# Attention stage: softmax-denominator matmuls gathered at the end of each query block, with a new semaphore and a re-spread of the row-maximum pieces

A Trainium2 kernel in raw Bass, reviewed for correctness before it was run.

## The reference

~~~python
import numpy as np
import jax
import jax.numpy as jnp
def _softmax(x, axis=-1):
    return jax.nn.softmax(x, axis=axis)
def _gelu(x):
    return jax.nn.gelu(x, approximate=True)
def _silu(x):
    return jax.nn.silu(x)
def _sigmoid(x):
    return jax.nn.sigmoid(x)
def _layernorm(x, axis=-1, eps=1e-05):
    m = jnp.mean(x, axis=axis, keepdims=True)
    v = jnp.var(x, axis=axis, keepdims=True)
    return (x - m) / jnp.sqrt(v + eps)
def _scatter_add(tgt, idx, src, axis=0):
    return tgt.at[idx].add(src)
def _segment_sum(src, seg, n):
    return jax.ops.segment_sum(src, seg, n)
kernel_name = 'mk_prb_d1_jaxref_r4_622d3a'
def setup_inputs(seed: int=0):
    np.random.seed(seed)
    _w = jnp.asarray
    def _L0_attn_setup():
        import jax, jax.numpy as jnp
        import numpy as np
        N_HEAD = 16
        N_KV = 4
        N_EMBD = 512
        HEAD_DIM = N_EMBD // N_HEAD
        GROUP = N_HEAD // N_KV
        key = jax.random.key(seed)
        ks = jax.random.split(key, 5)
        B, S = (2, 512)
        scale = 0.02
        return {'x': jax.random.normal(ks[0], (B, S, N_EMBD), dtype=jnp.float32), 'Wq': jax.random.normal(ks[1], (N_EMBD, N_EMBD), dtype=jnp.float32) * scale, 'Wk': jax.random.normal(ks[2], (N_EMBD, N_EMBD // GROUP), dtype=jnp.float32) * scale, 'Wv': jax.random.normal(ks[3], (N_EMBD, N_EMBD // GROUP), dtype=jnp.float32) * scale, 'Wo': jax.random.normal(ks[4], (N_EMBD, N_EMBD), dtype=jnp.float32) * scale}
    _L0_attn_in = _L0_attn_setup()
    def _L0_ffn_setup():
        import jax, jax.numpy as jnp
        import numpy as np
        B, S, H = (1, 256, 512)
        I = 352
        E = 32
        K = 6
        G = 8
        TG = 3
        NSH = 2
        SCALE = 16.0
        C = 96
        def _moe_forward(x3, gate_w, w_gate_up, w_down, ws_gate_up, ws_down):
            b, s, h = x3.shape
            x = x3.reshape(-1, h)
            T = x.shape[0]
            logits = x @ gate_w.T
            grouped = logits.reshape(T, G, E // G)
            group_scores = jnp.max(grouped, axis=-1)
            _, group_idx = jax.lax.top_k(group_scores, TG)
            group_keep = jnp.zeros((T, G), bool).at[jnp.arange(T)[:, None], group_idx].set(True)
            masked = jnp.where(group_keep[..., None], grouped, 0.0)
            scores = masked.reshape(T, E)
            probs = jax.nn.softmax(scores.astype(jnp.float32), axis=-1)
            topk_w, topk_idx = jax.lax.top_k(probs, K)
            topk_w = topk_w * SCALE
            flat_e = topk_idx.reshape(-1)
            tok_idx = jnp.repeat(jnp.arange(T), K)
            oh = jax.nn.one_hot(flat_e, E, dtype=jnp.int32)
            pos = jnp.take_along_axis(jnp.cumsum(oh, axis=0) - 1, flat_e[:, None], axis=1)[:, 0]
            valid = pos < C
            slot = jnp.where(valid, flat_e * C + pos, E * C)
            buf = jnp.zeros((E * C + 1, h), x.dtype).at[slot].set(x[tok_idx])
            xb = buf[:E * C].reshape(E, C, h)
            gu = jnp.einsum('ech,ehf->ecf', xb, w_gate_up)
            g, u = jnp.split(gu, 2, axis=-1)
            act = jax.nn.silu(g) * u
            yb = jnp.einsum('eci,eih->ech', act, w_down)
            yflat = jnp.concatenate([yb.reshape(E * C, h), jnp.zeros((1, h), yb.dtype)], axis=0)
            y_pairs = yflat[slot].reshape(T, K, h)
            out = jnp.einsum('tk,tkh->th', topk_w.astype(x.dtype), y_pairs)
            gu_s = x @ ws_gate_up
            gs, us = jnp.split(gu_s, 2, axis=-1)
            out = out + jax.nn.silu(gs) * us @ ws_down
            return out.reshape(b, s, h)
        key = jax.random.key(seed)
        ks = jax.random.split(key, 6)
        s = 0.02
        return {'hidden_states': jax.random.normal(ks[0], (B, S, H), jnp.float32), 'gate_w': jax.random.normal(ks[1], (E, H), jnp.float32) * s, 'w_gate_up': jax.random.normal(ks[2], (E, H, 2 * I), jnp.float32) * s, 'w_down': jax.random.normal(ks[3], (E, I, H), jnp.float32) * s, 'ws_gate_up': jax.random.normal(ks[4], (H, 2 * I * NSH), jnp.float32) * s, 'ws_down': jax.random.normal(ks[5], (I * NSH, H), jnp.float32) * s}
    _L0_ffn_in = _L0_ffn_setup()
    _d = {'L0_attn_x': _L0_attn_in['x'], 'L0_attn_Wq': _L0_attn_in['Wq'], 'L0_attn_Wk': _L0_attn_in['Wk'], 'L0_attn_Wv': _L0_attn_in['Wv'], 'L0_attn_Wo': _L0_attn_in['Wo'], 'L0_ffn_gate_w': _L0_ffn_in['gate_w'], 'L0_ffn_w_gate_up': _L0_ffn_in['w_gate_up'], 'L0_ffn_w_down': _L0_ffn_in['w_down'], 'L0_ffn_ws_gate_up': _L0_ffn_in['ws_gate_up'], 'L0_ffn_ws_down': _L0_ffn_in['ws_down']}
    _x0 = _d['L0_attn_x']
    _d['L0_attn_x'] = jax.random.normal(jax.random.fold_in(jax.random.key(seed), 1), (4, 2048, 512), dtype=_x0.dtype)
    del _x0
    return _d
def reference(L0_attn_x, L0_attn_Wq, L0_attn_Wk, L0_attn_Wv, L0_attn_Wo, L0_ffn_gate_w, L0_ffn_w_gate_up, L0_ffn_w_down, L0_ffn_ws_gate_up, L0_ffn_ws_down):
    def _L0_attn_ref(x, Wq, Wk, Wv, Wo):
        import jax, jax.numpy as jnp
        import numpy as np
        N_HEAD = 16
        N_KV = 4
        N_EMBD = 512
        HEAD_DIM = N_EMBD // N_HEAD
        GROUP = N_HEAD // N_KV
        B, S, _ = x.shape
        scale = HEAD_DIM ** (-0.5)
        q = (x @ Wq).reshape(B, S, N_KV, GROUP, HEAD_DIM)
        k = (x @ Wk).reshape(B, S, N_KV, HEAD_DIM)
        v = (x @ Wv).reshape(B, S, N_KV, HEAD_DIM)
        scores = jnp.einsum('bqkgd,bskd->bkgqs', q, k) * scale
        causal = jnp.triu(jnp.ones((S, S), dtype=bool), k=1)
        scores = jnp.where(causal, jnp.finfo(scores.dtype).min, scores)
        attn = jax.nn.softmax(scores, axis=-1)
        out = jnp.einsum('bkgqs,bskd->bqkgd', attn, v)
        out = out.reshape(B, S, N_EMBD)
        return out @ Wo
    def _L0_ffn_ref(hidden_states, gate_w, w_gate_up, w_down, ws_gate_up, ws_down):
        import jax, jax.numpy as jnp
        import numpy as np
        B, S, H = (1, 256, 512)
        I = 352
        E = 32
        K = 6
        G = 8
        TG = 3
        NSH = 2
        SCALE = 16.0
        C = 96
        def _moe_forward(x3, gate_w, w_gate_up, w_down, ws_gate_up, ws_down):
            b, s, h = x3.shape
            x = x3.reshape(-1, h)
            T = x.shape[0]
            logits = x @ gate_w.T
            grouped = logits.reshape(T, G, E // G)
            group_scores = jnp.max(grouped, axis=-1)
            _, group_idx = jax.lax.top_k(group_scores, TG)
            group_keep = jnp.zeros((T, G), bool).at[jnp.arange(T)[:, None], group_idx].set(True)
            masked = jnp.where(group_keep[..., None], grouped, 0.0)
            scores = masked.reshape(T, E)
            probs = jax.nn.softmax(scores.astype(jnp.float32), axis=-1)
            topk_w, topk_idx = jax.lax.top_k(probs, K)
            topk_w = topk_w * SCALE
            flat_e = topk_idx.reshape(-1)
            tok_idx = jnp.repeat(jnp.arange(T), K)
            oh = jax.nn.one_hot(flat_e, E, dtype=jnp.int32)
            pos = jnp.take_along_axis(jnp.cumsum(oh, axis=0) - 1, flat_e[:, None], axis=1)[:, 0]
            valid = pos < C
            slot = jnp.where(valid, flat_e * C + pos, E * C)
            buf = jnp.zeros((E * C + 1, h), x.dtype).at[slot].set(x[tok_idx])
            xb = buf[:E * C].reshape(E, C, h)
            gu = jnp.einsum('ech,ehf->ecf', xb, w_gate_up)
            g, u = jnp.split(gu, 2, axis=-1)
            act = jax.nn.silu(g) * u
            yb = jnp.einsum('eci,eih->ech', act, w_down)
            yflat = jnp.concatenate([yb.reshape(E * C, h), jnp.zeros((1, h), yb.dtype)], axis=0)
            y_pairs = yflat[slot].reshape(T, K, h)
            out = jnp.einsum('tk,tkh->th', topk_w.astype(x.dtype), y_pairs)
            gu_s = x @ ws_gate_up
            gs, us = jnp.split(gu_s, 2, axis=-1)
            out = out + jax.nn.silu(gs) * us @ ws_down
            return out.reshape(b, s, h)
        return _moe_forward(hidden_states, gate_w, w_gate_up, w_down, ws_gate_up, ws_down)
    x = L0_attn_x
    xn = _layernorm(x, axis=-1)
    x = x + _L0_attn_ref(xn, L0_attn_Wq, L0_attn_Wk, L0_attn_Wv, L0_attn_Wo) + _L0_ffn_ref(xn, L0_ffn_gate_w, L0_ffn_w_gate_up, L0_ffn_w_down, L0_ffn_ws_gate_up, L0_ffn_ws_down)
    return x
_drawn_inputs = setup_inputs
def setup_inputs(seed=0):
    import zlib
    import numpy as np
    out = dict(_drawn_inputs(seed))
    spreads = {}
    factors = {'L0_attn_Wq': 8.0,
     'L0_attn_Wk': 8.0,
     'L0_attn_Wv': 4.237,
     'L0_attn_Wo': 4.354,
     'L0_ffn_gate_w': 5.536,
     'L0_ffn_w_gate_up': 4.155,
     'L0_ffn_w_down': 4.193,
     'L0_ffn_ws_gate_up': 3.367,
     'L0_ffn_ws_down': 3.372}
    for name, (base, spread) in spreads.items():
        noise = np.random.default_rng([zlib.crc32(name.encode()), seed]).standard_normal(out[name].shape)
        drawn = base * np.exp(spread * noise) if base else spread * noise
        out[name] = jnp.asarray(drawn.astype(out[name].dtype))
    for name, factor in factors.items():
        out[name] = (out[name] * factor).astype(out[name].dtype)
    return out
~~~

## The kernel before

This version passed the check below.

Parts that the change does not touch are left out, as marked.

~~~python
from collections import deque
from contextlib import ExitStack
import concourse.bass as bass
from concourse import mybir
ALU = mybir.AluOpType
ACT = mybir.ActivationFunctionType
AX = mybir.AxisListType
F32 = mybir.dt.float32
F32R = mybir.dt.float32r
BF16 = mybir.dt.bfloat16
U32 = mybir.dt.uint32
ds = bass.ds
P = 128
B, S, D = 4, 2048, 512
T = B * S
NH, NKV, HD = 16, 4, 32
GROUP = NH // NKV
KC = D // P
CH = 512
NT = CH // P
NC = T // CH
JC = S // CH
SCALE = HD ** -0.5
EPS = 1e-5
E, TOPK, NG, TG, CAP, I = 32, 6, 8, 3, 96, 352
GE = E // NG
ROUTE_SCALE = 16.0
ISH = 2 * I
FM = (ISH + P - 1) // P
FT = ISH - (FM - 1) * P
NOSLOT = 100000.0
IC = (I + P - 1) // P
IT = I - (IC - 1) * P
NKT = S // P
BG = B * NKV
NEG = -1.0e30
LOWEST = -3.0e38
C_Q, C_K, C_V, C_GU = 0, D, D + P, D + 2 * P
WCOL = C_GU + 2 * ISH
R3 = 3 * HD
R = 3
MROW = GROUP * NKT
NQ = 4
WEXP = KC * 2 * I
WDN = (I + P - 1) // P * D
def carried(nc, ctx):
    def sb(name, shape, dt=F32):
        return ctx.enter_context(nc.sbuf_tensor(name, shape, dt))
    def sem(name):
        return ctx.enter_context(nc.semaphore(name))
# ... lines 51 to 102 left out
def gather_rows(nc, t, car, n):
    nc.gpsimd.indirect_dma_start(car["xb"][n % NQ], None, t["xn"],
                                 bass.IndirectOffsetOnAxis(ap=car["ids"][:, n, 0:1], axis=0),
                                 bounds_check=T + CAP - 1, oob_is_err=True).then_inc(car["x_in"][n % NQ], 16)
def scatter_rows(nc, t, car, ysb, n):
    nc.gpsimd.indirect_dma_start(t["base"], bass.IndirectOffsetOnAxis(ap=car["ids"][:, n, 0:1], axis=0),
                                 ysb[n % NQ][:], None, bounds_check=T + CAP - 1, oob_is_err=True,
                                 compute_op=ALU.add).then_inc(car["y_out"], 16)
def stage_a(nc, t, car):
    ctx = ExitStack()
    with ctx:
        def sb(name, shape, dt=F32):
            return ctx.enter_context(nc.sbuf_tensor(name, shape, dt))
        def ps(name, shape):
            return ctx.enter_context(nc.psum_tensor(name, shape, F32))
        def sem(name):
            return ctx.enter_context(nc.semaphore(name))
# ... lines 120 to 169 left out
        ACCB = 3
# ... lines 171 to 221 left out
        NACC = NKV + 3 + 2 * FM - 1
        FIRST_F = NKV + 3
# ... lines 224 to 229 left out
        NEAR = 2 * KC
# ... lines 231 to 234 left out
        NPC = len(pieces)
        stg = [y_sb[:, i, :] for i in range(NT)] + [v_f[:], sil[:], h_sb[:], v_t[:].rearrange("p t d -> p (t d)")]
        NST = len(stg)
        LATE = NPC - FM
# ... lines 239 to 356 left out
        def _(act):
# ... lines 358 to 368 left out
            def xhi(c):
                for k in range(KC):
                    act.wait_ge(xt_done, c * KC + k + 1)
                    nc.scalar.activation(x_hi[:, k, :], xtp[:, k % 2, :], ACT.Copy).then_inc(xhi_done, 1)
            def body(c, nxt, begin=False):
                def high(i):
                    act.wait_ge(acc_done, c * NACC + i + 3)
# ... lines 376 to 423 left out
        def _(dve):
            N_CHAIN = 20
# ... lines 426 to 430 left out
            V = nc.vector
# ... lines 432 to 493 left out
            wlo(range(NEAR, LATE))
            def body(c, nxt, begin=False):
                count[0] = 0
                def low(i):
# ... lines 498 to 581 left out
                def entries():
# ... lines 583 to 585 left out
                    dve.wait_ge(tab_out, c * (16 * NT * TOPK))
                    V.tensor_copy(slot[:], slk[:])
                    V.tensor_copy(pay[:, :, :, 0], tokf[:].unsqueeze(2).to_broadcast([P, NT, TOPK]))
                    link(V.tensor_scalar(pay[:, :, :, 1].bitcast(F32), v8[:, :, 0:TOPK], ROUTE_SCALE, None,
                                         ALU.mult), c)
                    V.tensor_scalar(tokf[:], tokf[:], float(CH), None, ALU.add).then_inc(slots_done, 1)
                low(4)
                if not nxt:
                    positions()
                    entries()
# ... lines 596 to 613 left out
                for i in range(NT):
                    if nxt and i == 2:
                        xlo(c + 1, (2, 3))
                    dve.wait_ge(y_done, c * NT + i + 1)
                    V.tensor_tensor(y_sb[:, i, :], yp[:, i % 2, :], y_sb[:, i, :], ALU.add).then_inc(ysb_done, 1)
                if nxt:
                    assert count[0] == N_CHAIN, count
            body(0, True, True)
            with dve.Fori(0, NC - 2) as c:
                body(c + 1, True)
            body(NC - 1, False)
        @block.tensor
        def _(pe):
            M = nc.tensor.matmul
            def transposes(c, ks=range(KC)):
                pe.wait_ge(ln_done, c * NT + NT)
                for k in ks:
                    if not isinstance(c, int) or c * KC + k >= 2:
                        pe.wait_ge(xlo_done, c * KC + k - 1)
                    for i in range(NT):
# ... lines 634 to 636 left out
            def product(c, i, col, width):
# ... lines 638 to 643 left out
                last.then_inc(acc_done, 1)
            def released(c, i):
                j = i - ACCB
                if j < 0:
# ... lines 648 to 656 left out
            def gate(c):
                for k in range(KC):
                    if k == KC - 1:
                        M(acc[0:E, 0, :], gw[:, k, 0:E], x_lo[:, k, :], start=False, stop=False)
                    last = M(acc[0:2 * E, 0, :], gw[:, k, :], x_hi[:, k, :], start=(k == 0), stop=(k == KC - 1))
                    if k < KC - 1:
                        M(acc[0:E, 0, :], gw[:, k, 0:E], x_lo[:, k, :], start=False, stop=False)
                last.then_inc(acc_done, 1)
            def body(c, nxt):
                pe.wait_ge(xlo_done, c * KC + KC)
                for i, col in enumerate([C_GU, C_V] + [C_Q + g * P for g in range(NKV)] + [C_K]):
                    released(c, i)
                    if i == 0:
                        pe.wait_ge(g_lo_done, 1)
# ... lines 671 to 688 left out
                for n in range(2 * FM - 1):
                    if n == (6 if nxt else 0):
# ... lines 691 to 699 left out
                        last.then_inc(pos_psum, 1)
                    released(c, FIRST_F + n)
                    pe.wait_ge(w_lo_done, split_by(C_GU + n * P))
                    product(c, FIRST_F + n, C_GU + n * P, P)
# ... lines 704 to 707 left out
                for i in range(NT):
                    if nxt and i == 2:
                        transposes(c + 1, (2, 3))
                    pe.wait_ge(ysb_done, c * NT + i + 1)
                    n = 0
                    for m in range(FM):
                        if i == 0 and m == FM - 1:
                            pe.wait_ge(hlo_done, c * FM + FM)
                        terms = ((h_hi, d_hi), (h_lo, d_hi), (h_hi, d_lo))
                        if m == FM - 1:
                            terms = ((h_hi, d_hi), (h_hi, d_lo))
                        for h, w in terms:
                            last = M(yp[:, i % 2, :], h[:, m, i * P:(i + 1) * P], w[:, m, :],
                                     start=(n == 0), stop=(m == FM - 1 and w is d_lo))
                            n += 1
                    last.then_inc(y_done, 1)
            pe.wait_ge(cst_in, 48)
            transposes(0)
            pe.wait_ge(init_v, 7)
            with pe.Fori(0, NC - 1) as c:
                body(c, True)
            body(NC - 1, False)
def maxima_pieces():
    pieces = []
    for qt in range(NKT):
        for h in range(GROUP):
            n = (qt + 1) * P
            for j in range((n + CH - 1) // CH):
                k0, w = j * CH, min(CH, n - j * CH)
                if w == P and j:
                    k0, w = k0 - P, 2 * P
                d = n - P - k0
                pieces.append((h, qt, j, k0, max(w, 2 * P), w, d if n - k0 == w else None))
    return pieces
def attention_steps():
    steps = [(j, kt, kt - JC * j) for j in range(JC) for kt in range(JC * (j + 1))]
    return [(j, kt, r if r >= 0 else -1) for j, kt, r in steps]
AHEAD = 20
PIECES_OF_PAIR = (7, 6, 7, 9, 8, 8, 7, 9, 8, 8, 12, 6, 8, 10, 8, 7, 9, 8, 8, 7)
def behind_scores(k):
    n, u = PIECES_OF_PAIR[k // 2], 2 * GROUP
    upto = [0] + [min(((x + 1) * n + u // 2) // u, n) for x in range(u)]
    upto[u] = n
    half = k % 2 * GROUP
    return [upto[x + 1] - upto[x] for x in range(half, half + GROUP)]
def maxima_by_step():
    first = [0]
    for x in range(2 * len(PIECES_OF_PAIR)):
        first.append(first[-1] + sum(behind_scores((x - AHEAD) % (2 * len(PIECES_OF_PAIR)))))
    assert first[-1] == len(maxima_pieces())
    return first
def block_ends():
    return [max(n for n, piece in enumerate(maxima_pieces()) if piece[1] // NT == c) for c in range(JC)]
def negate_block(dve, att, mred, c):
    n = c % JC
    V = dve
    neg, negt, mx = att["neg"], att["negt"], att["mx"]
    dve.wait_ge(att["mred_done"], mred)
    V.tensor_reduce(neg[:, c % 2, 0:GROUP * NT].rearrange("p (h q) -> p h q", q=NT),
                    mx[:].rearrange("p (h q) j -> p h q j", q=NKT)[:, :, n * NT:(n + 1) * NT, :], AX.X,
                    ALU.max, negate=True).then_inc(att["neg_done"], 1)
    dve.wait_ge(att["neg_done"], c + 1)
    if c >= 2:
# ... lines 771 to 780 left out
def carried_to_b(nc, ctx, car):
    def sb(name, shape, dt=F32):
        return ctx.enter_context(nc.sbuf_tensor(name, shape, dt))
    def sem(name):
        return ctx.enter_context(nc.semaphore(name))
# ... lines 786 to 799 left out
def stage_m(nc, t, car, att):
    ctx = ExitStack()
    with ctx:
        def sb(name, shape, dt=F32):
            return ctx.enter_context(nc.sbuf_tensor(name, shape, dt))
        def ps(name, shape):
            return ctx.enter_context(nc.psum_tensor(name, shape, F32))
        def sem(name):
            return ctx.enter_context(nc.semaphore(name))
# ... lines 809 to 836 left out
        NM = maxima_by_step()[AHEAD]
        ends = [n for n in block_ends() if n < NM]
        LAST = E - 2
# ... lines 840 to 843 left out
        LEAD = 2
# ... lines 845 to 875 left out
        def _(act):
# ... lines 877 to 887 left out
            for n in range(E):
# ... lines 889 to 892 left out
                for c, end in enumerate(ends):
                    if n and end in quota(n - 1):
                        maxima_row(act, att, 0, c)
                if n < E - 1:
# ... lines 897 to 899 left out
        def _(dve):
            V = nc.vector
# ... lines 902 to 940 left out
        def _(pe):
            M, TR = nc.tensor.matmul, nc.tensor.transpose
            def piece(n):
                h, qt, j, k0, w, wr, d = pieces[n]
                if h == 0 and j == 0 and qt % NT == 0:
                    pe.wait_ge(qk_in[0][qt // NT], 96)
                if n >= R:
                    pe.wait_ge(mred_done, n + 1)
                M(mps[:, n % R, 0:w], qst[0][0:R3, qt // NT, h, qt % NT * P:(qt % NT + 1) * P], kst[0][0:R3, k0:k0 + w],
                  start=True, stop=True).then_inc(m_done, 1)
            def rows(n):
                q = n % NQ
# ... lines 953 to 1002 left out
def stage_b(nc, t, car, att):
    ctx = ExitStack()
    with ctx:
        def sb(name, shape, dt=F32):
            return ctx.enter_context(nc.sbuf_tensor(name, shape, dt))
        def ps(name, shape):
            return ctx.enter_context(nc.psum_tensor(name, shape, F32))
        def sem(name):
            return ctx.enter_context(nc.semaphore(name))
        def two(name, shape, dt=F32):
            return [sb(f"{name}{p}", shape, dt) for p in range(2)]
        LAG = 2
        RP, HELD = 14, 7
        qst, kst, vst, mx, bias = (att[n] for n in ("qst", "kst", "vst", "mx", "bias"))
        psum2, num, den, rden, out, ident = (car[n] for n in ("psum2", "num", "den", "rden", "out", "ident"))
        prb = sb("prb", [P, RP, 2, CH])
        ones = sb("ones_b", [P, HD])
        wo = sb("wo", [P, KC, D])
        EL = GROUP * CH // P
        dsm = two("dsm", [P, EL])
        rsm = two("rsm", [P, EL])
        C0 = 24
        third_sum = sb("third_sum", [P, 2, 2, CH])
        sums = [*psum2, [third_sum[:, q] for q in range(2)]]
        NB = 7
        banks = ps("banks", [P, NB, CH])
        ops = ps("ops", [P, CH])
        init_v = sem("init_b")
        qk_in, v_in, c_in, m_done, mred_done = (
            att[n] for n in ("qk_in", "v_in", "c_in", "m_done", "mred_done"))
        att_out, att_done, den_done = (car[n] for n in ("att_out", "att_done", "den_done"))
        den_out = sem("den_out")
        dsm_in = sem("dsm_in")
        rsm_done = sem("rsm_done")
        rec_out = sem("rec_out")
        rden_in = sem("rden_in")
        s_done = sem("s_done")
        exp_done = sem("exp_done")
        sel_done = sem("sel_done")
        pv_done = sem("pv_done")
        add_done = sem("add_done")
        ones_done = sem("ones_done")
        num_done = sem("num_done")
        steps = attention_steps()
        NK = len(steps)
        NU = GROUP * NK
        fours = [n for n, (j, kt, r) in enumerate(steps) if r < 0 and kt % 4 == 0]
        NF = len(fours)
        ADDS = 6
        END = BG - 1
        def direct(bg, gi):
            return bg == END and fours[gi] >= NK - AHEAD + 4
        def added(bg, gi, n):
            fewer = sum(2 for g in range(gi) if direct(bg, g))
            return ADDS * (bg * NF + gi) - fewer + n
        INVERTED, SCALED = LAG + 5, LAG + 8
        diag = [n for n, (j, kt, r) in enumerate(steps) if r >= 0]
        lasts = [n for n, (j, kt, r) in enumerate(steps) if r == 3]
        def third(f, pr):
            return f + 4 + pr if f + 4 in diag else f + 3
        def fourth(f, pr):
            return f + 6 + pr if f + 4 in diag else f + 4
        def slot(bg, k, pr):
            return (2 * (NK * bg + k) + pr) % RP
        def fours_of(j):
            return [gi for gi, f in enumerate(fours) if steps[f][0] == j]
        def opened_at(bg, j):
            taken = [fours[gi] + 3 for gi in fours_of(j) if direct(bg, gi)]
            return min(taken + [lasts[j] - 3])
        pieces = maxima_pieces()
        NM = len(pieces)
        ends = block_ends()
        first = maxima_by_step()
        def maxima(bg, k):
            if k >= NK - AHEAD:
                x = k - (NK - AHEAD)
                return [(bg + 1, n) for n in range(first[x], first[x + 1])] if bg < END else []
            x = k + AHEAD
            return [(bg, n) for n in range(first[x], first[x + 1])]
        def bank_table():
            scored = deque((n, "free", 0) for n in range(R))
            reduced = deque((n, "free", 0) for n in range(R, NB))
            held, table = [], {}
            def take(ring, item, kind, count):
                table[item] = ring.popleft()
                if item[0] == "sums":
                    bg, j = item[1:]
                    held.append((GROUP * (NK * bg + lasts[j] + LAG + 1) + 3, (table[item][0], kind, count)))
                else:
                    ring.append((table[item][0], kind, count))
            def outputs(bg, k):
                j = steps[k][0]
                if k == opened_at(bg, j):
                    take(reduced if bg < END or scored else last_ring, ("sums", bg, j), "taken", bg * JC + j + 2)
            last_ring = deque()
            for bg in range(BG):
                for k in range(NK):
                    todo = maxima(bg, k)
                    if bg == END and not todo and scored:
                        last_ring.extend(reduced)
                        last_ring.extend(scored)
# ... lines 1104 to 1106 left out
                    for h in range(GROUP):
                        for wait, entry in list(held):
                            if wait <= GROUP * (NK * bg + k) + h:
                                held.remove((wait, entry))
                                (reduced if scored else last_ring).append(entry)
                        take(scored or last_ring, ("score", bg, GROUP * k + h), "scored",
                             bg * NU + GROUP * k + h + 1 + R)
                        for g, n in todo[sum(count[:h]):sum(count[:h + 1])]:
                            take(reduced, ("piece", g, n), "reduced", g * NM + n + 1 + R)
                    if k % 2:
                        for x in (k - 1 - LAG, k - LAG):
                            if bg or x >= 0:
                                outputs(bg + x // NK, x % NK)
            for x in (NK - 2, NK - 1):
                outputs(END, x)
            return table
# ... lines 1123 to 1127 left out
        def _(sp):
# ... lines 1129 to 1170 left out
            for i in range(BG // 2 - 1):
                for p in range(2):
                    blocks(i, p)
                    for c in range(JC):
                        sp.wait_ge(s_done, (2 * i + p) * NU + GROUP * (lasts[-2] + 1 + NT * (c + 1)))
                        load_qk(sp, t, att, i + 1, p, c)
                    sp.wait_ge(pv_done, (2 * i + p) * NK + NK + 8)
                    load_v(sp, t, att, i + 1, p)
            sp.dma_start(wo[:], t["w_o"].rearrange("(k p) n -> p k n", p=P)).then_inc(car["wo_in"], 16)
# ... lines 1180 to 1185 left out
        def _(pool):
# ... lines 1187 to 1190 left out
            def group(bg, prev):
                for k in range(NK):
                    if not prev and k == 8:
                        pool.wait_ge(att["ey_done"], E)
                        pool.wait_ge(car["y_out"], 16 * (E - 1))
                        scatter_rows(nc, t, car, att["ysb"], E - 1)
                    if steps[k][2] >= 0:
                        q0 = steps[k][2] * P
                        for pr in range(2):
                            pool.wait_ge(exp_done, bg * NU + GROUP * k + 2 * pr + 2 + R)
                            blk = prb[:, slot(bg, k, pr), :, q0:q0 + P]
                            nc.gpsimd.affine_select(out=blk, in_=blk, compare_op=ALU.is_ge, fill=0.0, base=0,
                                                    pattern=[[0, 2], [1, P]], channel_multiplier=-1).then_inc(sel_done, 1)
                    if k - SCALED in lasts:
                        normalize(bg, lasts.index(k - SCALED))
                    if prev and k == SCALED - 1:
                        normalize(bg - 1, JC - 1)
                    for gi, f in enumerate(fours):
                        G = bg * NF + gi
                        for pr in range(2):
                            acc4 = sums[G % 3][pr][:]
                            if k == f + 2:
                                pool.wait_ge(exp_done, bg * NU + GROUP * (f + 1) + 2 * pr + 2 + R)
                                pool.wait_ge(ones_done, 2 * G + pr + 1)
                                nc.gpsimd.tensor_tensor(acc4, prb[:, slot(bg, f, pr)],
                                                        prb[:, slot(bg, f + 1, pr)], ALU.add).then_inc(add_done, 1)
                            elif k == third(f, pr) or (k == fourth(f, pr) and not direct(bg, gi)):
                                n = f + 2 if k == third(f, pr) else f + 3
                                pool.wait_ge(exp_done, bg * NU + GROUP * n + 2 * pr + 2 + R)
                                pool.wait_ge(add_done, added(bg, gi, 2 * (n - f - 2) + pr + 1))
                                nc.gpsimd.tensor_tensor(acc4, acc4, prb[:, slot(bg, n, pr)],
                                                        ALU.add).then_inc(add_done, 1)
            pool.sem_inc(att_done, 2)
            pool.wait_ge(att["ey_done"], E - 1)
            pool.wait_ge(car["y_out"], 16 * (E - 2))
            scatter_rows(nc, t, car, att["ysb"], E - 2)
            group(0, False)
            for bg in range(1, BG):
                group(bg, True)
            pool.wait_ge(car["y_out"], 16 * E)
        @block.scalar
        def _(act):
            act.sem_inc(exp_done, R)
            act.sem_inc(num_done, 1)
            act.sem_inc(den_done, 1)
            def take_outputs(bg, j):
                act.wait_ge(pv_done, bg * NK + lasts[j] + 1 + 8)
                act.wait_ge(att_done, bg * JC + j + 1)
                nc.scalar.activation(num[j % 2][:], ops[:], ACT.Copy).then_inc(num_done, 1)
            def take_denominators(bg, j):
                if fours_of(j):
                    act.wait_ge(ones_done, 2 * (bg * NF + fours_of(j)[-1]) + 2 + 6)
                nc.scalar.activation(den[j % 2][:], bank("sums", bg, j), ACT.Copy).then_inc(den_done, 1)
            def group(bg, p, nxt, prev=True):
                for k, (j, kt, r) in enumerate(steps):
                    q0 = max(r, 0) * P
                    for back in (2,):
                        for g, n in maxima(bg, k - back) if k >= back else maxima(bg - 1, NK + k - back) if bg else []:
                            if n in ends:
                                maxima_row(act, att, g % 2, JC * g + ends.index(n))
                    ended = []
                    if k - LAG - 1 in lasts:
                        ended = [(bg, lasts.index(k - LAG - 1))]
                    if prev and k == LAG:
                        ended = [(bg - 1, JC - 1)]
                    for chunk in ended:
                        take_outputs(*chunk)
                    if not nxt and C0 <= k < C0 + 2 * KC:
                        n = (k - C0) % KC
                        if k < C0 + KC:
                            act.wait_ge(car["wo_in"], 16)
                            act.wait_ge(s_done, (BG - 1) * NU)
                            nc.scalar.activation(car["wo_hi"][:, n, :], wo[:, n, :], ACT.Copy).then_inc(car["w_hi_c"], 1)
                        else:
                            act.wait_ge(car["a_ld0"], 16)
                            nc.scalar.activation(car["a_hi0"][:, n, :], car["a_in0"][:, n, :].bitcast(F32),
                                                 ACT.Copy).then_inc(car["hi_first"], 1)
                    act.wait_ge(pv_done, bg * NK + k + 1 + 8 - HELD)
                    kk = k - HELD
                    gi = [n for n, f in enumerate(fours) if f <= kk % NK < f + 4]
                    if gi and (kk >= 0 or prev):
                        of = bg - 1 if kk < 0 else bg
                        taken = (2, 2, 4, 4 if direct(of, gi[0]) else 6)[kk % NK - fours[gi[0]]]
                        act.wait_ge(add_done, added(of, gi[0], taken))
                    for h in range(GROUP):
                        act.wait_ge(s_done, bg * NU + GROUP * k + h + 1)
                        nc.scalar.activation(prb[:, slot(bg, k, h // 2), h % 2, q0:CH],
                                             bank("score", bg, GROUP * k + h)[:, q0:CH], ACT.Exp, scale=SCALE).then_inc(exp_done, 1)
                        for chunk in ended:
                            if h == 1:
                                take_denominators(*chunk)
                if not nxt:
                    take_outputs(bg, JC - 1)
                    take_denominators(bg, JC - 1)
            group(0, 0, True, prev=False)
            for bg in range(1, BG - 1):
                group(bg, bg % 2, True)
            group(BG - 1, 1, False)
        @block.vector
        def _(dve):
            V = nc.vector
# ... lines 1292 to 1304 left out
            def invert(bg, j):
                dve.wait_ge(dsm_in, 16 * (bg * JC + j + 1))
                V.reciprocal(rsm[j % 2][:], dsm[j % 2][:]).then_inc(rsm_done, 1)
            def group(bg, p, nxt, prev=True):
                for k in range(NK):
                    if not nxt and C0 <= k < C0 + 2 * KC:
                        n = (k - C0) % KC
                        if k < C0 + KC:
# ... lines 1313 to 1319 left out
                    for g, n in maxima(bg, k):
                        reduce(g, n)
                    if k - INVERTED in lasts:
                        invert(bg, lasts.index(k - INVERTED))
                    if prev and k == INVERTED - 1:
                        invert(bg - 1, JC - 1)
            group(0, 0, True, prev=False)
            for bg in range(1, BG - 1):
                group(bg, bg % 2, True)
            group(BG - 1, 1, False)
        @block.tensor
        def _(pe):
            M, TR = nc.tensor.matmul, nc.tensor.transpose
            def released(*item):
                _, kind, count = where[item]
                if kind == "scored":
                    pe.wait_ge(exp_done, count)
                elif kind == "reduced":
                    pe.wait_ge(mred_done, count)
                elif kind == "taken":
                    pe.wait_ge(den_done, count)
            def piece(bg, n):
                h, qt, j, k0, w, wr, d = pieces[n]
                p = bg % 2
                if h == 0 and j == 0 and qt % NT == 0:
                    pe.wait_ge(qk_in[p][qt // NT], 96 * (bg // 2) + 96)
                released("piece", bg, n)
                M(bank("piece", bg, n)[:, 0:w], qst[p][0:R3, qt // NT, h, qt % NT * P:(qt % NT + 1) * P], kst[p][0:R3, k0:k0 + w],
                  start=True, stop=True).then_inc(m_done, 1)
            pe.wait_ge(init_v, 1)
            pe.sem_inc(pv_done, 8)
            pe.sem_inc(ones_done, 6)
            def scores(bg, p, k, h):
                j, kt, r = steps[k]
                q0 = min(max(r, 0) * P, CH - 2 * P)
                u = GROUP * k + h
                if kt == 0 and h == 0:
                    pe.wait_ge(c_in, 16 * NT * (JC * bg + j + 1))
                released("score", bg, u)
                M(bank("score", bg, u)[:, q0:CH], kst[p][0:R3 + 1, kt * P:(kt + 1) * P],
                  qst[p][0:R3 + 1, j, h, q0:CH], start=True, stop=True).then_inc(s_done, 1)
            def output(bg, p, k):
                j, kt, r = steps[k]
                q0 = max(r, 0) * P
                pe.wait_ge(exp_done, bg * NU + GROUP * (k + 1) + R)
                if r >= 0:
                    pe.wait_ge(sel_done, bg * 2 * len(diag) + 2 * diag.index(k) + 2)
                if kt == 0:
                    pe.wait_ge(num_done, bg * JC + j + 1)
                for h in range(GROUP):
                    last = M(ops[HD * h:HD * (h + 1), q0:CH], vst[p][:, kt, :],
                             prb[:, slot(bg, k, h // 2), h % 2, q0:CH], start=(kt == 0), stop=(r == 3),
                             skip_group_check=True)
                alone = any(k == fours[gi] + 3 and direct(bg, gi) for gi in fours_of(j))
                if r >= 0 or alone:
                    last = sum_of_step(bg, k)
                last.then_inc(pv_done, 1)
                if r == 3:
                    for gi in fours_of(j):
                        sum_of_four(bg, gi)
            def sum_of_step(bg, k):
                j, kt, r = steps[k]
                q0 = max(r, 0) * P
                opens = k == opened_at(bg, j)
                if opens:
                    released("sums", bg, j)
                dps = bank("sums", bg, j)
                for h in range(GROUP):
                    last = M(dps[HD * h:HD * (h + 1), q0:CH], ones[:],
                             prb[:, slot(bg, k, h // 2), h % 2, q0:CH], start=opens, stop=(r == 3 and not fours_of(j)),
                             skip_group_check=True)
                return last
            def sum_of_four(bg, gi):
                j = steps[fours[gi]][0]
                dps = bank("sums", bg, j)
                for pr in range(2):
                    pe.wait_ge(add_done, added(bg, gi, (ADDS - 2 if direct(bg, gi) else ADDS) - 1 + pr))
                    for hh in range(2):
                        h = 2 * pr + hh
                        last = M(dps[HD * h:HD * (h + 1), :], ones[:], sums[(bg * NF + gi) % 3][pr][:, hh, :],
                                 start=False, stop=(gi == fours_of(j)[-1]), skip_group_check=True)
                    last.then_inc(ones_done, 1)
                return last
            def group(bg, p, nxt, prev=True):
                for k in range(NK):
                    todo, count = maxima(bg, k), behind_scores(k)
                    for h in range(GROUP):
                        scores(bg, p, k, h)
                        for g, n in todo[sum(count[:h]):sum(count[:h + 1])]:
                            piece(g, n)
                    if k % 2:
                        for x in (k - 1 - LAG, k - LAG):
                            if x >= 0:
                                output(bg, p, x)
                            elif prev:
                                output(bg - 1, 1 - p, NK + x)
                if not nxt:
                    for x in (NK - 2, NK - 1):
                        output(bg, p, x)
            def ready(bg, p):
                pe.wait_ge(v_in[p], 16 * (bg // 2) + 16)
            ready(0, 0)
            group(0, 0, True, prev=False)
            for bg in range(1, BG - 1):
                ready(bg, bg % 2)
                group(bg, bg % 2, True)
            ready(BG - 1, 1)
            group(BG - 1, 1, False)
def stage_c(nc, t, car):
    ctx = ExitStack()
    with ctx:
        def sb(name, shape, dt=F32):
            return ctx.enter_context(nc.sbuf_tensor(name, shape, dt))
        def sem(name):
            return ctx.enter_context(nc.semaphore(name))
# ... lines 1435 to 1442 left out
        LAST = BG * JC - 1
        NQ = 4
        y = [sb(f"y_c{q}", [P, NT, D]) for q in range(NQ)]
        ops = ctx.enter_context(nc.psum_tensor("cps", [P, 8, D], F32))
# ... lines 1447 to 1469 left out
        def _(sp):
            def body(i, nxt):
                for q in range(NQ):
                    c = NQ * i + q
                    if not nxt and q == NQ - 3:
                        sp.wait_ge(att_done, LAST + 3)
                        sp.dma_start(t["att"][B - 1, NKV - 1, :, (JC - 1) * CH:S], out[LAST % 2]).then_inc(att_out, 16)
                        sp.wait_ge(att_out, 16 * (LAST + 2))
                    if nxt or q < NQ - 2:
                        sp.wait_ge(lo_done, c + 1)
                        sp.sem_inc(sp_pass, 1)
                        load_att(sp, c + 2, q % 2)
                    if nxt or q < NQ - 3:
                        sp.wait_ge(y_st[(q + 3) % NQ], 16 * i + 16)
                        sp.sem_inc(sp_pass, 1)
# ... lines 1485 to 1489 left out
            with sp.Fori(0, NC // NQ - 1) as i:
                body(i, True)
            body(NC // NQ - 1, False)
        @block.gpsimd
        def _(pool):
# ... lines 1495 to 1497 left out
        def _(act):
# ... lines 1499 to 1506 left out
            act.sem_inc(hi_done, 1)
            def body(i, after=True):
                for q in range(NQ):
                    if q or after:
                        high(i, q)
                    if q or after:
                        store(NQ * i + q - 1, (q - 1) % NQ)
            body(0, False)
            with act.Fori(0, NC // NQ - 1) as i:
                body(i + 1)
# ... lines 1517 to 1520 left out
        def _(dve):
            V = nc.vector
# ... lines 1523 to 1526 left out
            def body(i, nxt):
                for q in range(NQ):
                    c = NQ * i + q
                    if q < NQ - 1 or nxt:
                        low(c + 1, (q + 1) % 2)
                    dve.wait_ge(y_ld[q], 16 * i + 16)
                    for n in range(NT):
                        dve.wait_ge(o_done, NT * (c + 2) + n + 1)
                        V.tensor_tensor(y[q][:, n, :], ops[:, NT * (q % 2) + n, :], y[q][:, n, :],
                                        ALU.add).then_inc(y_done, 1)
            body(0, True)
            dve.wait_ge(den_done, LAST + 2)
            for part in range(NT):
                cols = slice(part * P, (part + 1) * P)
                V.reciprocal(rden[LAST % 2][:, cols], den[LAST % 2][:, cols]).then_inc(rden_done, 1)
            with dve.Fori(0, NC // NQ - 2) as i:
                body(i + 1, True)
            body(NC // NQ - 1, False)
        @block.tensor
        def _(pe):
# ... lines 1547 to 1561 left out
def host_constants(np):
    tri = np.tril(np.ones((NG, NG), np.float32), -1).reshape(-1)
    row = np.concatenate([np.arange(E), np.arange(E) * CAP, tri]).astype(np.float32)
    cst = np.concatenate([np.tile(row, (P, 1)), (np.arange(P)[:, None] + P * np.arange(NT)[None, :])], 1)
# ... lines 1566 to 1569 left out
def host_layout(np, a):
    gu = a["L0_ffn_ws_gate_up"]
    cols = []
    for m in range(FM):
        w = min(P, ISH - m * P)
        cols += [gu[:, m * P:m * P + w], gu[:, ISH + m * P:ISH + m * P + w]]
    w_a = np.concatenate([a["L0_attn_Wq"], a["L0_attn_Wk"], a["L0_attn_Wv"]] + cols, 1)
# ... lines 1577 to 1581 left out
def scratch(nc, out, dbg=()):
    def dram(name, shape, dt):
        return nc.dram_tensor(name, shape, dt, **({"kind": "ExternalOutput"} if name in dbg else {})).ap()
# ... lines 1585 to 1589 left out
def kernel(**inputs):
# ... lines 1591 to 1595 left out
    for name, a in {**host_layout(_np, inputs), **host_constants(_np)}.items():
        arrays[f"in_{name}"] = a
        t[name] = nc.dram_tensor(f"in_{name}", a.shape, mybir.dt.from_np(a.dtype), kind="ExternalInput").ap()
    t["out"] = nc.dram_tensor("out", [T, D], F32, kind="ExternalOutput").ap()
# ... lines 1600 to 1611 left out
~~~

## The change

The change shortens the time for which a query block holds a PSUM bank for its softmax denominators. The sums of the four diagonal steps leave the individual `output` calls and run together after the sums of four, at the last step of the block, so `opened_at` moves to `lasts[j]`. A new semaphore, `sums_done`, tells the scalar engine when the denominators are complete and when the diagonal `prb` slots may be overwritten. `PIECES_OF_PAIR` is re-spread to use the bank time this frees.

~~~diff
--- before.py
+++ after.py
@@ -742,9 +742,9 @@
 def attention_steps():
     steps = [(j, kt, kt - JC * j) for j in range(JC) for kt in range(JC * (j + 1))]
     return [(j, kt, r if r >= 0 else -1) for j, kt, r in steps]
 AHEAD = 20
-PIECES_OF_PAIR = (7, 6, 7, 9, 8, 8, 7, 9, 8, 8, 12, 6, 8, 10, 8, 7, 9, 8, 8, 7)
+PIECES_OF_PAIR = (8, 7, 8, 8, 8, 8, 9, 9, 7, 7, 11, 7, 9, 10, 8, 7, 8, 8, 8, 5)
 def behind_scores(k):
     n, u = PIECES_OF_PAIR[k // 2], 2 * GROUP
     upto = [0] + [min(((x + 1) * n + u // 2) // u, n) for x in range(u)]
     upto[u] = n
@@ -1041,8 +1041,9 @@
         sel_done = sem("sel_done")
         pv_done = sem("pv_done")
         add_done = sem("add_done")
         ones_done = sem("ones_done")
+        sums_done = sem("sums_done")
         num_done = sem("num_done")
         steps = attention_steps()
         NK = len(steps)
         NU = GROUP * NK
@@ -1067,9 +1068,9 @@
         def fours_of(j):
             return [gi for gi, f in enumerate(fours) if steps[f][0] == j]
         def opened_at(bg, j):
             taken = [fours[gi] + 3 for gi in fours_of(j) if direct(bg, gi)]
-            return min(taken + [lasts[j] - 3])
+            return min(taken + [lasts[j]])
         pieces = maxima_pieces()
         NM = len(pieces)
         ends = block_ends()
         first = maxima_by_step()
@@ -1237,10 +1238,9 @@
                 act.wait_ge(pv_done, bg * NK + lasts[j] + 1 + 8)
                 act.wait_ge(att_done, bg * JC + j + 1)
                 nc.scalar.activation(num[j % 2][:], ops[:], ACT.Copy).then_inc(num_done, 1)
             def take_denominators(bg, j):
-                if fours_of(j):
-                    act.wait_ge(ones_done, 2 * (bg * NF + fours_of(j)[-1]) + 2 + 6)
+                act.wait_ge(sums_done, bg * JC + j + 1)
                 nc.scalar.activation(den[j % 2][:], bank("sums", bg, j), ACT.Copy).then_inc(den_done, 1)
             def group(bg, p, nxt, prev=True):
                 for k, (j, kt, r) in enumerate(steps):
                     q0 = max(r, 0) * P
@@ -1266,8 +1266,10 @@
                             nc.scalar.activation(car["a_hi0"][:, n, :], car["a_in0"][:, n, :].bitcast(F32),
                                                  ACT.Copy).then_inc(car["hi_first"], 1)
                     act.wait_ge(pv_done, bg * NK + k + 1 + 8 - HELD)
                     kk = k - HELD
+                    if kk % NK in diag and (kk >= 0 or prev):
+                        act.wait_ge(sums_done, (bg + kk // NK) * JC + steps[kk % NK][0] + 1)
                     gi = [n for n, f in enumerate(fours) if f <= kk % NK < f + 4]
                     if gi and (kk >= 0 or prev):
                         of = bg - 1 if kk < 0 else bg
                         taken = (2, 2, 4, 4 if direct(of, gi[0]) else 6)[kk % NK - fours[gi[0]]]
@@ -1370,35 +1372,42 @@
                     last = M(ops[HD * h:HD * (h + 1), q0:CH], vst[p][:, kt, :],
                              prb[:, slot(bg, k, h // 2), h % 2, q0:CH], start=(kt == 0), stop=(r == 3),
                              skip_group_check=True)
                 alone = any(k == fours[gi] + 3 and direct(bg, gi) for gi in fours_of(j))
-                if r >= 0 or alone:
-                    last = sum_of_step(bg, k)
-                last.then_inc(pv_done, 1)
+                if alone:
+                    sum_of_step(bg, k).then_inc(pv_done, 1)
+                else:
+                    last.then_inc(pv_done, 1)
                 if r == 3:
                     for gi in fours_of(j):
                         sum_of_four(bg, gi)
+                    for x in range(k - 3, k + 1):
+                        last = sum_of_step(bg, x)
+                    last.then_inc(sums_done, 1)
             def sum_of_step(bg, k):
                 j, kt, r = steps[k]
                 q0 = max(r, 0) * P
-                opens = k == opened_at(bg, j)
+                opens = k == (lasts[j] - 3 if not fours_of(j) else opened_at(bg, j))
                 if opens:
                     released("sums", bg, j)
                 dps = bank("sums", bg, j)
                 for h in range(GROUP):
                     last = M(dps[HD * h:HD * (h + 1), q0:CH], ones[:],
-                             prb[:, slot(bg, k, h // 2), h % 2, q0:CH], start=opens, stop=(r == 3 and not fours_of(j)),
+                             prb[:, slot(bg, k, h // 2), h % 2, q0:CH], start=opens, stop=(r == 3),
                              skip_group_check=True)
                 return last
             def sum_of_four(bg, gi):
                 j = steps[fours[gi]][0]
+                opens = gi == fours_of(j)[0] and opened_at(bg, j) == lasts[j]
+                if opens:
+                    released("sums", bg, j)
                 dps = bank("sums", bg, j)
                 for pr in range(2):
                     pe.wait_ge(add_done, added(bg, gi, (ADDS - 2 if direct(bg, gi) else ADDS) - 1 + pr))
                     for hh in range(2):
                         h = 2 * pr + hh
                         last = M(dps[HD * h:HD * (h + 1), :], ones[:], sums[(bg * NF + gi) % 3][pr][:, hh, :],
-                                 start=False, stop=(gi == fours_of(j)[-1]), skip_group_check=True)
+                                 start=opens, stop=False, skip_group_check=True)
                     last.then_inc(ones_done, 1)
                 return last
             def group(bg, p, nxt, prev=True):
                 for k in range(NK):
~~~

## The check

The check is the build for the chip, then a run in the instruction-level simulator with its race detector on. The run must end, and the outputs must be finite and agree with the reference within bounds. The ways it can end:

A. it passes
B. a data race: two accesses to the same memory (SBUF, PSUM or DRAM) that nothing orders, a PSUM bank conflict among them
C. a semaphore race: a wait that different increments can meet, or an increment or clear that is not ordered with a wait and can change what the wait sees
D. deadlock or hang: instructions wait on each other for ever, whether the build finds the cycle, the simulator stops, or the run times out
E. NaN or inf turns up in an output or on the way
F. wrong values: finite, but they differ from the reference by more than the check allows
G. a read of memory that was never written or still holds another tile's data, or an access out of bounds
H. the build refuses the kernel: no space, an operand or instruction that the hardware rules do not allow, or a check of the builder such as low-precision accumulation
I. the chip stops the program with an error

## The review, before the run

Stage B has 40 steps per group: `lasts` = 3, 11, 23, 39 and `fours` = 4, 12, 16, 24, 28, 32. Only the last group has direct fours, at 24, 28 and 32.

**Who opens the sums bank (least trusted place).**
- Block 0 has no fours. `sum_of_step` opens at `lasts[j] - 3` = 0 with `q0` = 0, so the whole bank is opened. This is sound.
- Block 3 of the last group opens at step 27, and the later fours and steps accumulate. This is sound.
- Every other block has `opened_at(bg, j)` = `lasts[j]`. `sum_of_four` opens the bank with `start=opens` on its first four. Then `for x in range(k - 3, k + 1)` runs `sum_of_step`, whose test is `opens = k == (lasts[j] - 3 if not fours_of(j) else opened_at(bg, j))`.
- At x = `lasts[j]` that test is true again. For block 1 it reads 11 == 11.

The repeated `released` wait is harmless because it is already met. The four matmuls of step `lasts[j]`, however, run with `start=True` on columns 384:512. The Trainium skill's PSUM page states that such a matmul clears the written bits and overwrites its outputs. The sums of four and any earlier diagonal terms in those columns are lost. Columns 0:384 keep their data. `skip_group_check=True` silences any group-check complaint.

The last 128 queries of blocks 1 to 3 therefore divide by the sum over their own 128-key block only. The numerator still covers every key.

**Size of the error.** Wq and Wk have spread 0.16, so scaled scores have a standard deviation near 13. The row maximum over 900 to 1900 keys sits about 3.3 deviations up.
- Query 384 of a block keeps one unmasked key, its own, so its denominator is exp(self − max). That is commonly e^-40 and sometimes below e^-87.
- At that point `V.reciprocal(rsm...)`, or the product with `num`, overflows fp32.
- There are 16·4·3 − 4 = 188 such (head, query) cases. With the spread of |q|, each has roughly a 0.4% chance of overflow. About 0.8 events are expected, or slightly better than even odds of at least one inf.
- An inf that went on to stage C would meet the hi/lo split there, where inf − inf is NaN. Without such an event the output is finite and wrong by many orders of magnitude.

**Diagonal `prb` slots.** PE now reads them later, after `pv_done`. ACT overwrites step k−7 only after `act.wait_ge(sums_done, (bg + kk // NK) * JC + steps[kk % NK][0] + 1)`. For kk < 0 the count is 4·bg, the previous group's last block. Ordered.

**Deadlock.** `output(lasts)` runs after the scores of step `lasts`+2. ACT first needs `sums_done` at step `lasts`+3 (`take_denominators`, h = 1), and for slot reuse at `lasts`+4. PE's wait on `den_done` for the returned bank comes no earlier than h = 3 of `lasts`+3. No cycle was found.

**Counts.** `sums_done` rises once per block, matching `bg * JC + j + 1`. `pv_done` still rises once per step, on the sum when `alone`. `ones_done` keeps two increments per four.

**Bank table.** `outputs` takes the bank at `opened_at`, which matches PE's program order for block 0, the fours and the direct case. The last group's block 2 takes from `last_ring`, whose oldest entry waits on a score of step 24. That wait can be met.

**Pieces.** The new tuple sums to 160, equal to 4·40 pieces. Stage M takes 81 instead of 83, and its block ends stay 15 and 47. Block 2's 48 pieces finish at step 3 (needed at 12), and block 3's at step 19 (needed at 24).

**Shapes and dtypes** are unchanged, and one semaphore is added.

The overwritten denominators are certain by reading. What stays open is whether the data produce an inf or only huge finite values.

Chances: A 2%, B 1%, C 0.5%, D 1%, E 50%, F 43.5%, G 1%, H 0.5%, I 0.5%.

Forecast: E

## The result

The version produced NaN or inf.

~~~text
NonfiniteError: y_sb has 18 nonfinite elements, 0.0274658203125%
~~~

## The repair

A later version passed the same check. Against the failing version:

~~~diff
--- before.py
+++ after.py
@@ -1380,19 +1380,19 @@
                 if r == 3:
                     for gi in fours_of(j):
                         sum_of_four(bg, gi)
                     for x in range(k - 3, k + 1):
                         last = sum_of_step(bg, x)
                     last.then_inc(sums_done, 1)
             def sum_of_step(bg, k):
                 j, kt, r = steps[k]
                 q0 = max(r, 0) * P
-                opens = k == (lasts[j] - 3 if not fours_of(j) else opened_at(bg, j))
+                opens = k == (opened_at(bg, j) if fours_of(j) else lasts[j] - 3) and k != lasts[j]
                 if opens:
                     released("sums", bg, j)
                 dps = bank("sums", bg, j)
                 for h in range(GROUP):
                     last = M(dps[HD * h:HD * (h + 1), q0:CH], ones[:],
                              prb[:, slot(bg, k, h // 2), h % 2, q0:CH], start=opens, stop=(r == 3),
                              skip_group_check=True)
                 return last
             def sum_of_four(bg, gi):
~~~

## Why

**The fault.** For a block with fours and no direct ones, `opened_at(bg, j)` is now `lasts[j]`. Two places use that value to decide who opens the denominator bank.

- `sum_of_four` opens it on the first four: `opens = gi == fours_of(j)[0] and opened_at(bg, j) == lasts[j]`, then `start=opens`.
- `sum_of_step` tests `opens = k == (lasts[j] - 3 if not fours_of(j) else opened_at(bg, j))`, which is true once more at the step `lasts[j]`.

In `output` the sums of four run first. Then `for x in range(k - 3, k + 1)` ends with `x = lasts[j]`, where r is 3 and `q0` is 384. For block 1 the test reads 11 == 11. Its four matmuls carry `start=True` into columns 384:512, one per 32-partition quadrant. They replace the accumulated sums there with the sum over the last 128 keys alone.

This hits blocks 1 to 3 of every group, except block 3 of the last one. There `opened_at` is 27, from the direct four at 24, so the test is false at 39. Block 0 opens at step 0 and is also right.

**From there to the message.** The numerator still covers every key, and its exponentials are taken against the row maximum over all keys. The denominator of query 384 is a single exponential, its own key's. When that key scores far below the maximum, the quotient becomes huge.

The message gives 18 elements as 0.0274658203125%, so the inspected access had 65536 elements, as many as one [128, 512] tile. The stage C add, `V.tensor_tensor(y[q][:, n, :], ops[:, NT * (q % 2) + n, :], y[q][:, n, :],`, has that shape, with a token per partition and 512 output columns. Stage B's `num`, copied from the [128, 512] `ops`, has it too, with 32 partitions to a head and 512 queries along the columns; the product of `num` with `rden` is in lines left out of the print.

An inf or NaN in an attention row would enter every one of that token's 512 columns through the output projection. Eighteen is fewer than 512. If the stage C add is the access, the attention values of that tile were still finite, and the overflow came in the projection, in some columns only. If the access reads the product with `num`, 18 can be some of the 32 features of one head at one query, which is the route the review named. The count alone does not decide between the two.

**The repair.** It changes one line, adding `and k != lasts[j]`. At the closing step `opens` is now false, so step `lasts[j]` accumulates. `sum_of_four` stays the only opener where it opens, and the openings at `lasts[j] - 3` (block 0) and at 27 (direct case) remain. The swap of the two arms of the conditional changes nothing by itself. The second `released` call in the affected blocks also goes, but that wait was already met. This is a cure, since the full sum is kept. `sums_done`, the bank table and the new `PIECES_OF_PAIR` are the same in the version that passed, so none of them made the failure.

**Not settled.** The printed stage C tensors are named `y_c{q}`, while `y_sb` is printed here only as a stage A name. How the tool came to that name is not shown; reuse of the same SBUF bytes would fit. Which tokens were hit is not shown. Neither is whether values written earlier, in PSUM or in stage B, were also inspected.

## On a chip

Yes. By the Trainium skill's page on PSUM, a matmul that starts a group overwrites its outputs whatever they held, and such a mistake gives wrong numbers and no error. The last 128 queries of the affected blocks would be divided by truncated sums, giving huge values and possibly overflow; no run on a chip is shown.

## The review in hindsight

The review was right. The step that decided it was to run the closing loop to its last x with numbers: "At x = `lasts[j]` that test is true again. For block 1 it reads 11 == 11." It then sized the truncated denominator against the spread of the scores, which put E ahead of F.

Of the places the review named for the overflow, the reciprocal into `rsm` covers [128, 16], or 2048 elements, and cannot be the reported access. The product with `num` is not excluded by the message. The estimate "slightly better than even odds" counts query 384 of each block alone. The queries just after it keep a few keys each in the truncated sum and add to the chance of overflow, so the estimate is on the low side in that respect.

## What to carry to other kernels

When the opening matmul of a PSUM accumulation moves to another helper, list every matmul of the group in issue order and evaluate its start flag with real indices. A start clears the written bits of the whole bank in the quadrants it writes, so in each bank and 32-partition quadrant the flag should be true for the first matmul alone (or, on trn2 after a memset of the region to 0, for none) while any group there is still open, even if the groups use different columns. Do this for each kind of block, because here only those with fours and no direct ones were wrong. With `skip_group_check=True` no group check stopped the second start in this version, so hand evaluation is needed. A softmax denominator that loses terms while the maximum still covers all keys can end in overflow and not merely in wrong values.
